# Expert-weight load schedule, padding split between two DMA queues, and the order of routing, bank use and first shared-expert turns

A Trainium2 kernel in raw Bass, reviewed for correctness before it was run.

## The reference

~~~python
import numpy as np
import jax
import jax.numpy as jnp
def _softmax(x, axis=-1):
    return jax.nn.softmax(x, axis=axis)
def _gelu(x):
    return jax.nn.gelu(x, approximate=True)
def _silu(x):
    return jax.nn.silu(x)
def _sigmoid(x):
    return jax.nn.sigmoid(x)
def _layernorm(x, axis=-1, eps=1e-05):
    m = jnp.mean(x, axis=axis, keepdims=True)
    v = jnp.var(x, axis=axis, keepdims=True)
    return (x - m) / jnp.sqrt(v + eps)
def _scatter_add(tgt, idx, src, axis=0):
    return tgt.at[idx].add(src)
def _segment_sum(src, seg, n):
    return jax.ops.segment_sum(src, seg, n)
kernel_name = 'mk_flamingo_gated_d1_seqx_r8_892359'
def setup_inputs(seed: int=0):
    np.random.seed(seed)
    _w = jnp.asarray
    def _rec_inputs():
        import jax
        import jax.numpy as jnp
        _rk = jax.random.key(seed)
        x = 0.5 + 0.2887 * jax.random.normal(jax.random.fold_in(_rk, 1), (4, 256, 256), jnp.float32)
        _lenS = 256 - jax.random.randint(jax.random.fold_in(_rk, 7), (4,), 0, max(1, 256 // 4) + 1, jnp.int32)
        _lenS2 = 256 - jax.random.randint(jax.random.fold_in(_rk, 8), (4,), 0, max(1, 256 // 4) + 1, jnp.int32)
        _ctx_512P = jax.random.normal(jax.random.fold_in(_rk, 11), (4, 16, 64), jnp.float32)
        _ctx_512c = jax.random.dirichlet(jax.random.fold_in(_rk, 511), 0.3 * jnp.ones((16,), jnp.float32), (4, 256))
        _ctx_512t = jnp.einsum('bsk,bkd->bsd', _ctx_512c, _ctx_512P)
        _ctx_512t = _ctx_512t * jax.lax.rsqrt(jnp.mean(jnp.square(_ctx_512t)) + 1e-12) * 0.953939
        ctx_512 = 7.22013e-05 + 1.00017 * (_ctx_512t + 0.3 * jax.random.normal(jax.random.fold_in(_rk, 611), (4, 256, 64), jnp.float32))
        _g = jax.random.normal(jax.random.fold_in(_rk, 9001), (2, 1), jnp.float32)
        _g = jnp.sign(_g) * jnp.maximum(jnp.abs(_g), 1.0) + (_g == 0) * 1.0
        g_xattn = _g[0]
        g_ffn = _g[1]
        return (x, ctx_512, g_xattn, g_ffn)
    x, ctx_512, g_xattn, g_ffn = _rec_inputs()
    def _L0_xattn_setup():
        import jax, jax.numpy as jnp
        import numpy as np
        P_ASEM = 0.6
        key = jax.random.key(seed)
        k1, k2, k3 = jax.random.split(key, 3)
        B, N, D = (8, 256, 64)
        x = jax.random.normal(k1, (B, N, D), dtype=jnp.float32)
        adj = jax.random.uniform(k2, (B, N, N), dtype=jnp.float32)
        bound = 1.0 / np.sqrt(2 * D)
        W = jax.random.uniform(k3, (1, 2 * D), dtype=jnp.float32, minval=-bound, maxval=bound)
        b = jnp.zeros((1,), dtype=jnp.float32)
        return {'x': x, 'adj': adj, 'W': W, 'b': b}
    _L0_xattn_all = _L0_xattn_setup()
    _L0_xattn_in = {k: v for k, v in _L0_xattn_all.items() if k in ('W', 'b')}
    del _L0_xattn_all
    def _L0_ffn_setup():
        import jax, jax.numpy as jnp
        import numpy as np
        H = 256
        M = 176
        E = 32
        TOPK = 6
        G = 8
        TOPK_G = 4
        SH = 2
        B, S = (1, 128)
        key = jax.random.key(seed)
        ks = jax.random.split(key, 9)
        sc = 0.02
        return {'x': jax.random.normal(ks[0], (B, S, H), dtype=jnp.float32), 'w_router': jax.random.normal(ks[1], (H, E), dtype=jnp.float32) * sc, 'corr_bias': jax.random.normal(ks[2], (E,), dtype=jnp.float32) * 0.1, 'gate_w': jax.random.normal(ks[3], (E, H, M), dtype=jnp.float32) * sc, 'up_w': jax.random.normal(ks[4], (E, H, M), dtype=jnp.float32) * sc, 'down_w': jax.random.normal(ks[5], (E, M, H), dtype=jnp.float32) * sc, 'sh_gate_w': jax.random.normal(ks[6], (H, M * SH), dtype=jnp.float32) * sc, 'sh_up_w': jax.random.normal(ks[7], (H, M * SH), dtype=jnp.float32) * sc, 'sh_down_w': jax.random.normal(ks[8], (M * SH, H), dtype=jnp.float32) * sc}
    _L0_ffn_all = _L0_ffn_setup()
    _L0_ffn_in = {k: v for k, v in _L0_ffn_all.items() if k in ('w_router', 'corr_bias', 'gate_w', 'up_w', 'down_w', 'sh_gate_w', 'sh_up_w', 'sh_down_w')}
    del _L0_ffn_all
    return {'x': x, 'ctx_512': ctx_512, 'g_xattn': g_xattn, 'g_ffn': g_ffn, 'L0_xattn_W': _L0_xattn_in['W'], 'L0_xattn_b': _L0_xattn_in['b'], 'L0_ffn_w_router': _L0_ffn_in['w_router'], 'L0_ffn_corr_bias': _L0_ffn_in['corr_bias'], 'L0_ffn_gate_w': _L0_ffn_in['gate_w'], 'L0_ffn_up_w': _L0_ffn_in['up_w'], 'L0_ffn_down_w': _L0_ffn_in['down_w'], 'L0_ffn_sh_gate_w': _L0_ffn_in['sh_gate_w'], 'L0_ffn_sh_up_w': _L0_ffn_in['sh_up_w'], 'L0_ffn_sh_down_w': _L0_ffn_in['sh_down_w']}
def reference(x, ctx_512, g_xattn, g_ffn, L0_xattn_W, L0_xattn_b, L0_ffn_w_router, L0_ffn_corr_bias, L0_ffn_gate_w, L0_ffn_up_w, L0_ffn_down_w, L0_ffn_sh_gate_w, L0_ffn_sh_up_w, L0_ffn_sh_down_w):
    import jax
    import jax.numpy as jnp
    def _L0_xattn_ref(x, adj, W, b):
        import jax, jax.numpy as jnp
        import numpy as np
        P_ASEM = 0.6
        D = x.shape[-1]
        Wi = W[:, :D]
        Wj = W[:, D:]
        si = jnp.einsum('bnd,d->bn', x, Wi[0])
        sj = jnp.einsum('bnd,d->bn', x, Wj[0])
        xij = jax.nn.sigmoid(si[:, :, None] + sj[:, None, :] + b[0])
        return P_ASEM * xij + (1.0 - P_ASEM) * adj
    def _L0_ffn_ref(x, w_router, corr_bias, gate_w, up_w, down_w, sh_gate_w, sh_up_w, sh_down_w):
        import jax, jax.numpy as jnp
        import numpy as np
        H = 256
        M = 176
        E = 32
        TOPK = 6
        G = 8
        TOPK_G = 4
        SH = 2
        B, S = (1, 128)
        b, s, h = x.shape
        xf = x.reshape(-1, h)
        T = xf.shape[0]
        logits = xf @ w_router
        scores = jax.nn.sigmoid(logits)
        sfc = scores + corr_bias
        grp = sfc.reshape(T, G, E // G)
        top2, _ = jax.lax.top_k(grp, 2)
        group_scores = top2.sum(-1)
        _, gidx = jax.lax.top_k(group_scores, TOPK_G)
        group_mask = jax.nn.one_hot(gidx, G, dtype=jnp.float32).sum(axis=1) > 0
        score_mask = jnp.repeat(group_mask, E // G, axis=1)
        masked = jnp.where(score_mask, sfc, -jnp.inf)
        _, topk_idx = jax.lax.top_k(masked, TOPK)
        topk_w = jnp.take_along_axis(scores, topk_idx, axis=1)
        combine = jnp.zeros((T, E), dtype=x.dtype).at[jnp.arange(T)[:, None], topk_idx].add(topk_w)
        g = jnp.einsum('th,ehm->etm', xf, gate_w)
        u = jnp.einsum('th,ehm->etm', xf, up_w)
        eo = jnp.einsum('etm,emh->eth', jax.nn.silu(g) * u, down_w)
        routed = jnp.einsum('te,eth->th', combine, eo)
        shared = jax.nn.silu(xf @ sh_gate_w) * (xf @ sh_up_w) @ sh_down_w
        return (routed + shared).reshape(b, s, h)
    x = x + jnp.tanh(g_xattn[0]) * _L0_xattn_ref(ctx_512, _layernorm(x, axis=-1), L0_xattn_W, L0_xattn_b)
    x = x + jnp.tanh(g_ffn[0]) * _L0_ffn_ref(_layernorm(x, axis=-1), L0_ffn_w_router, L0_ffn_corr_bias, L0_ffn_gate_w, L0_ffn_up_w, L0_ffn_down_w, L0_ffn_sh_gate_w, L0_ffn_sh_up_w, L0_ffn_sh_down_w)
    return x
_drawn_inputs = setup_inputs
def setup_inputs(seed=0):
    import zlib
    import numpy as np
    out = dict(_drawn_inputs(seed))
    spreads = {}
    factors = {'L0_ffn_w_router': 4.16,
     'L0_ffn_corr_bias': 3.511,
     'L0_ffn_gate_w': 2.938,
     'L0_ffn_up_w': 2.907,
     'L0_ffn_down_w': 2.915,
     'L0_ffn_sh_gate_w': 2.894,
     'L0_ffn_sh_up_w': 2.829,
     'L0_ffn_sh_down_w': 2.845}
    for name, (base, spread) in spreads.items():
        noise = np.random.default_rng([zlib.crc32(name.encode()), seed]).standard_normal(out[name].shape)
        drawn = base * np.exp(spread * noise) if base else spread * noise
        out[name] = jnp.asarray(drawn.astype(out[name].dtype))
    for name, factor in factors.items():
        out[name] = (out[name] * factor).astype(out[name].dtype)
    return out
~~~

## The kernel before

This version passed the check below.

~~~python
from contextlib import ExitStack
import concourse.bass as bass
from concourse import mybir
F32 = mybir.dt.float32
BF16 = mybir.dt.bfloat16
I32 = mybir.dt.int32
ALU = mybir.AluOpType
ACT = mybir.ActivationFunctionType
P = 128
P_ASEM = 0.6
EPS = 1e-5
TOPK = 6
GROUPS = 8
TOPK_GROUPS = 4
RING = 6
ABSENT = -3.0e38
CHOSEN = 3.0e38
BARRED = -1.0e30
def gated_xattn_moe(nc, x, ctx, g_xattn, g_ffn, w_adj, b_adj, w_router, corr_bias, gate_w, up_w, down_w,
                    sh_gate_w, sh_up_w, sh_down_w, out):
    B, N, H = x.shape
    D = ctx.shape[2]
    E, _, M = gate_w.shape
    T = B * N
    J = T // P
    HALVES = N // P
    K = H // P
    M2 = M - P
    SH = sh_gate_w.shape[1] // M
    PER = E // GROUPS
    PAIRS = T * TOPK
    TILES = (PAIRS - E) // P + E
    FULL, REST = TILES // RING, TILES % RING
    ROW = H + E + 1
    REGION = T + P
    IDLE = E * REGION
    GROUP = J // B
    SUMS = 2
    FIRST = E // 2
    ACT_PADS = J
    TABLE_TURN = 8
    UNITS = J * SH
    with ExitStack() as stack:
        def sb(name, shape, dt=F32):
            return stack.enter_context(nc.sbuf_tensor(name, shape, dt))
        def bank(name):
            return stack.enter_context(nc.psum_tensor(name, [P, 512], F32))
        def sem(name):
            return stack.enter_context(nc.semaphore(name))
        rows_dram = nc.dram_tensor("rows_dram", [IDLE + P, ROW], F32, kind="Internal").ap()
        sums_dram = [nc.dram_tensor(f"sum{i}_dram", [T + P, H], F32, kind="Internal").ap() for i in range(SUMS)]
        wgu = sb("wgu", [P, E, K, 2 * M])
        wd0 = sb("wd0", [P, E, H])
        wd1 = sb("wd1", [M2, E, H])
        sgu = sb("sgu", [P, SH, K, 2 * M])
        sd0 = sb("sd0", [P, SH, H])
        sd1 = sb("sd1", [M2, SH, H])
        xs = sb("xs", [P, J, H])
        rows = sb("rows", [P, J, ROW])
        xn = rows[:, :, 0:H]
        comb = rows[:, :, H:H + E]
        xnT = sb("xnT", [P, K, T])
        ctxT = xnT[0:D, 0, :]
        ident = sb("ident", [P, P])
        before = sb("before", [P, P], BF16)
        ones = sb("ones", [P, P], BF16)
        pad_rows = sb("pad_rows", [P, ROW])
        region = sb("region", [P, E])
        region_i = sb("region_i", [P, E], I32)
        part_i = sb("part_i", [P, 1], I32)
        part_f = sb("part_f", [P, 1])
        wij = sb("wij", [D, 2])
        wj_wide = sb("wj_wide", [D, P])
        badj = sb("badj", [P, 1])
        gates = sb("gates", [P, 2])
        tg = sb("tg", [P, 2])
        kx = sb("kx", [P, 2])
        cb = sb("cb", [P, E])
        wr = sb("wr", [P, K, E])
        stats = sb("stats", [P, J, 6])
        mv = sb("mv", [P, J, 2])
        rstd = sb("rstd", [P, J])
        rstd2 = sb("rstd2", [P, J])
        power = sb("power", [P, J])
        xa = sb("xa", [P, J])
        xc = sb("xc", [P, J])
        sib = sb("sib", [P, J])
        scores = sb("scores", [P, J, E])
        gkey = sb("gkey", [P, J, GROUPS + 8 - TOPK_GROUPS])
        gmark = sb("gmark", [P, J, GROUPS + 8 - TOPK_GROUPS])
        best = sb("best", [P, J, 8])
        key = sb("key", [P, J, E + 8 - TOPK])
        mark = sb("mark", [P, J, E + 8 - TOPK])
        chosen = sb("chosen", [P, J, E])
        chosen_b = sb("chosen_b", [P, J, E], BF16)
        cnt_i = sb("cnt_i", [P, 2, E], I32)
        ntile = sb("ntile", [P, E])
        tend = sb("tend", [P, E])
        tbase = sb("tbase", [P, E])
        zero_e = sb("zero_e", [P, E])
        row_i = sb("row_i", [P, J, 8], I32)
        past = sb("past", [P, E])
        cur = sb("cur", [P, E])
        tile_of = sb("tile_of", [P, 2])
        used = sb("used", [P, 1])
        tiles = sb("tiles", [2, P], I32)
        pad_at = sb("pad_at", [1, E], I32)
        idx = sb("idx", [P, RING], I32)
        wt = sb("wt", [P, RING])
        sg = sb("sg", [P, 2, M])
        h = sb("h", [P, 2, M])
        hT = sb("hT", [P, 2, 2, P])
        work = sb("work", [P, 4, H])
        rows_flat = rows[:, :, :].rearrange("p j c -> p (j c)")
        xg = rows_flat[:, 0:RING * ROW].rearrange("p (s c) -> p s c", s=RING)
        xT = rows_flat[:, RING * ROW:RING * ROW + 2 * H].rearrange("p (s k t) -> p s k t", s=2, k=K)
        sums = [w.rearrange("p (j c) -> p j c", c=H) for w in
                (rows_flat[:, 0:J * H], xnT[:, :, :].rearrange("p k t -> p (k t)"))]
        LAST_SUM = (TILES - 1) % SUMS
        ends = [(1 - LAST_SUM, sums[0]), (LAST_SUM, sums[1])]
        ctx_sb = work[:, 0:2, :].rearrange("p a (b d) -> p (a b) d", d=D)
        sig = work[:, 0:4, :]
        sfc = work[:, 0, :].rearrange("p (j e) -> p j e", e=E)
        y = xnT[:, :, :].rearrange("p k t -> p (k t)")[:, 0:RING * H].rearrange("p (s c) -> p s c", s=RING)
        scoresT = hT[0:E, :, :, :].rearrange("p a k t -> p (a k t)")[:, 0:GROUP * P]
        pair = chosen[:, :, :].rearrange("p j e -> p (j e)").rearrange("p (a b) -> p a b", a=4)
        pX = [bank(f"pX{i}") for i in range(2)]
        pG = [bank(f"pG{i}") for i in range(2)]
        pH = [bank(f"pH{i}") for i in range(2)]
        pY = [bank(f"pY{i}") for i in range(2)]
        sj_banks = [pG[0], pG[1], pY[0], pY[1]]
        xn_banks = [pX[0], pX[1], pG[0], pG[1]]
        si_bank, logit_bank, score_bank = pH[0], pH[0], pH[1]
        pos_banks = [pX[0], pX[1], pX[0], pX[1]]
        count_bank, table_bank = pX[0], pX[1]
        s_xin = [sem(f"s_xin{b}") for b in range(B)]
        s_ctx, s_small, s_cb, s_wr = sem("s_ctx"), sem("s_small"), sem("s_cb"), sem("s_wr")
        s_shw, s_expw = sem("s_shw"), [sem("s_expw0"), sem("s_expw1")]
        s_const, s_clear = sem("s_const"), sem("s_clear")
        s_dve = sem("s_dve")
        s_pool = sem("s_pool")
        s_table = sem("s_table")
        s_tanh, s_ctxT, s_ctxTc, s_wide, s_sj, s_sib = (sem(n) for n in
            ("s_tanh", "s_ctxT", "s_ctxTc", "s_wide", "s_sj", "s_sib"))
        s_var, s_rstd, s_sig, s_x1 = sem("s_var"), sem("s_rstd"), sem("s_sig"), sem("s_x1")
        s_xn, s_xnT, s_xnTc, s_logit, s_scoreT, s_scored, s_score = (sem(n) for n in
            ("s_xn", "s_xnT", "s_xnTc", "s_logit", "s_scoreT", "s_scored", "s_score"))
        s_chosen, s_pos, s_count, s_slot, s_tile_of, s_tableT, s_tiles, s_pad_at = (sem(n) for n in
            ("s_chosen", "s_pos", "s_count", "s_slot", "s_tile_of", "s_tableT", "s_tiles", "s_pad_at"))
        s_pads, s_scat = sem("s_pads"), sem("s_scat")
        s_gu, s_silu, s_h, s_hT, s_hTc, s_y, s_yc = (sem(n) for n in
            ("s_gu", "s_silu", "s_h", "s_hT", "s_hTc", "s_y", "s_yc"))
        s_xT, s_xTc, s_taken = sem("s_xT"), sem("s_xTc"), sem("s_taken")
        s_go = sem("s_go")
        s_load = [sem(f"s_load{i}") for i in range(RING)]
        s_add = [sem(f"s_add{i}") for i in range(RING)]
        s_sums = [[sem(f"s_sum{i}_{b}") for b in range(B)] for i in range(SUMS)]
        s_fin, s_out = sem("s_fin"), sem("s_out")
        x_rows = x.rearrange("b (h p) c -> p (b h) c", p=P)
        out_rows = out.rearrange("b (h p) c -> p (b h) c", p=P)
        block = stack.enter_context(nc.Block())
        def load_experts(eng, half):
            for e in range(half * FIRST, (half + 1) * FIRST, 4):
                for w, cols in ((gate_w, slice(0, M)), (up_w, slice(M, 2 * M))):
                    eng.dma_start(wgu[:, e:e + 4, :, cols].rearrange("p e k m -> p (e k) m"),
                                  w[e:e + 4].rearrange("e (k p) m -> p (e k) m", p=P)).then_inc(s_expw[half], 16)
                eng.dma_start(wd0[:, e:e + 4, :], down_w[e:e + 4, 0:P, :].rearrange("e p c -> p e c")).then_inc(s_expw[half], 16)
                eng.dma_start(wd1[:, e:e + 4, :], down_w[e:e + 4, P:M, :].rearrange("e p c -> p e c")).then_inc(s_expw[half], 16)
        @block.sync
        def _(sp):
            sp.dma_start(ctx_sb, ctx.rearrange("b (h p) d -> p (b h) d", p=P)).then_inc(s_ctx, 16)
            for b in range(B):
                sp.dma_start(xs[:, b * HALVES:(b + 1) * HALVES, :],
                             x_rows[:, b * HALVES:(b + 1) * HALVES, :]).then_inc(s_xin[b], 16)
            sp.dma_start(wr[:, :, :], w_router.rearrange("(k p) e -> p k e", p=P)).then_inc(s_wr, 16)
            for s in range(SH):
                cols = slice(s * M, (s + 1) * M)
                sp.dma_start(sgu[:, s, :, 0:M], sh_gate_w[:, cols].rearrange("(k p) m -> p k m", p=P)).then_inc(s_shw, 16)
                sp.dma_start(sgu[:, s, :, M:2 * M], sh_up_w[:, cols].rearrange("(k p) m -> p k m", p=P)).then_inc(s_shw, 16)
                sp.dma_start(sd0[:, s, :], sh_down_w[s * M:s * M + P, :]).then_inc(s_shw, 16)
                sp.dma_start(sd1[:, s, :], sh_down_w[s * M + P:(s + 1) * M, :]).then_inc(s_shw, 16)
            load_experts(sp, 0)
            load_experts(sp, 1)
            sp.wait_ge(s_const, 4)
            sp.dma_start(rows_dram[IDLE:IDLE + P, :], pad_rows[:, :]).then_inc(s_pads, 16)
            sp.wait_ge(s_pad_at, 1)
            with sp.Fori(0, (E - ACT_PADS) // 4) as q:
                for i in range(4):
                    at = sp.value_load(pad_at[0:1, bass.ds(q * 4 + i, 1)], min_val=0, max_val=IDLE - P)
                    sp.dma_start(rows_dram[bass.ds(at, P), :], pad_rows[:, :]).then_inc(s_pads, 16)
            sp.wait_ge(s_pads, 16 * (E + 1))
            sp.wait_ge(s_scat, 16 * J * TOPK)
            sp.wait_ge(s_tiles, 1)
            def load(t, s):
                at = sp.value_load(tiles[1:2, bass.ds(t, 1)], min_val=0, max_val=IDLE)
                sp.dma_start(xg[:, s, :], rows_dram[bass.ds(at, P), :]).then_inc(s_load[s], 16)
            def reload(i, s):
                t = i * RING + s
                sp.wait_ge(s_xT, t - (RING - 1))
                sp.wait_ge(s_taken, t - (RING - 1))
                load(t, s)
            for s in range(RING):
                load(s, s)
            with sp.Fori(1, FULL) as i:
                for s in range(RING):
                    reload(i, s)
            for s in range(REST):
                reload(FULL, s)
            sp.wait_ge(s_taken, TILES)
            sp.wait_ge(s_xTc, TILES)
            for i, into in ends:
                for s in range(i, RING, SUMS):
                    sp.wait_ge(s_add[s], 16 * (FULL + (s < REST)))
                for b in range(B):
                    js = slice(b * HALVES, (b + 1) * HALVES)
                    sp.dma_start(into[:, js, :],
                                 sums_dram[i][0:T, :].rearrange("(j p) c -> p j c", p=P)[:, js, :]).then_inc(s_sums[i][b], 16)
            for b in range(B):
                sp.wait_ge(s_fin, b + 1)
                sp.dma_start(out_rows[:, b * HALVES:(b + 1) * HALVES, :],
                             xs[:, b * HALVES:(b + 1) * HALVES, :]).then_inc(s_out, 16)
            sp.wait_ge(s_out, 16 * B)
        @block.gpsimd
        def _(pool):
            made = [0]
            def chain(ins):
                made[0] += 1
                ins.then_inc(s_pool, 1)
                pool.wait_ge(s_pool, made[0])
            chain(pool.memset(ident[:, :], 0.0))
            pool.affine_select(out=ident[:, :], in_=ident[:, :], compare_op=ALU.not_equal, fill=1.0,
                               base=0, pattern=[[-1, P]], channel_multiplier=1).then_inc(s_const, 1)
            pool.memset(power[:, :], -0.5)
            pool.memset(ones[:, :], 1.0).then_inc(s_const, 1)
            chain(pool.memset(before[:, :], 0.0))
            chain(pool.affine_select(out=before[:, :], in_=before[:, :], compare_op=ALU.is_ge, fill=1.0,
                                     base=0, pattern=[[-1, P]], channel_multiplier=1))
            pool.iota(part_i[:, :], pattern=[[0, 1]], base=0, channel_multiplier=1)
            chain(pool.iota(region_i[:, :], pattern=[[REGION, E]], base=1, channel_multiplier=0))
            pool.tensor_copy(region[:, :], region_i[:, :])
            pool.tensor_copy(part_f[:, :], part_i[:, :])
            pool.iota(rows[:, :, H + E:ROW].bitcast(I32).rearrange("p j o -> p (j o)"), pattern=[[P, J]], base=0,
                      channel_multiplier=1).then_inc(s_const, 1)
            chain(pool.memset(pad_rows[:, :], 0.0))
            chain(pool.iota(pad_rows[:, H + E:ROW].bitcast(I32), pattern=[[0, 1]], base=T, channel_multiplier=1))
            pool.sem_inc(s_const, 1)
            pool.wait_ge(s_var, 1)
            pool.tensor_tensor(out=rstd[:, :], in0=rstd[:, :], in1=power[:, :], op=ALU.pow).then_inc(s_rstd, 1)
            for b in range(B):
                g = slice(b * GROUP, (b + 1) * GROUP)
                pool.wait_ge(s_var, b + 2)
                pool.tensor_tensor(out=rstd2[:, g], in0=rstd2[:, g], in1=power[:, g], op=ALU.pow).then_inc(s_rstd, 1)
            for i in range(SUMS):
                pool.dma_start(sums_dram[i].rearrange("(j p) c -> p j c", p=P),
                               pad_rows[:, 0:H].unsqueeze(1).to_broadcast([P, J + 1, H])).then_inc(s_clear, 16)
            for j in range(J):
                pool.wait_ge(s_slot, j // GROUP + 1)
                for k in range(TOPK):
                    pool.indirect_dma_start(rows_dram[:, :], bass.IndirectOffsetOnAxis(ap=row_i[:, j, k:k + 1], axis=0),
                                            rows[:, j, :], None).then_inc(s_scat, 16)
            pool.wait_ge(s_clear, 16 * SUMS)
            def turn(i, s, first=False):
                t = i * RING + s
                if not first or s >= SUMS:
                    pool.wait_ge(s_add[(s - SUMS) % RING], 16 * i + (16 if s >= SUMS else 0))
                pool.wait_ge(s_yc, t + (J + 1))
                pool.sem_inc(s_go, 1)
                pool.indirect_dma_start(sums_dram[s % SUMS][:, :], bass.IndirectOffsetOnAxis(ap=idx[:, s:s + 1], axis=0),
                                        y[:, s, :], None, compute_op=ALU.add).then_inc(s_add[s], 16)
            for s in range(RING):
                turn(0, s, first=True)
            with pool.Fori(1, FULL) as i:
                for s in range(RING):
                    turn(i, s)
            for s in range(REST):
                turn(FULL, s)
        @block.scalar
        def _(act):
            for c in range(2):
                act.dma_start(wij[:, c:c + 1], w_adj[:, c * D:(c + 1) * D].rearrange("o d -> d o")).then_inc(s_small, 16)
            act.dma_start(gates[:, 0:1], g_xattn.partition_broadcast(P)).then_inc(s_small, 16)
            act.dma_start(gates[:, 1:2], g_ffn.partition_broadcast(P)).then_inc(s_small, 16)
            act.dma_start(badj[:, :], b_adj.partition_broadcast(P)).then_inc(s_small, 16)
            act.dma_start(cb[:, :], corr_bias.partition_broadcast(P)).then_inc(s_cb, 16)
            act.wait_ge(s_small, 80)
            nc.scalar.activation(tg[:, :], gates[:, :], ACT.Sigmoid).then_inc(s_table, 1)
            act.wait_ge(s_table, 1)
            nc.scalar.activation(tg[:, :], gates[:, :], ACT.Tanh).then_inc(s_tanh, 1)
            for c in range(2):
                act.wait_ge(s_ctxT, c + 1)
                nc.scalar.activation(ctxT[:, c * 512:(c + 1) * 512], pX[c][0:D, :], ACT.Copy).then_inc(s_ctxTc, 1)
            act.wait_ge(s_sib, 1)
            for j in range(J):
                nc.scalar.activation(xs[:, j, :], xs[:, j, :], ACT.Identity, scale=xa[:, j:j + 1],
                                     bias=xc[:, j:j + 1]).then_inc(s_sig, 1)
                if j % HALVES == 0:
                    act.wait_ge(s_sj, j // HALVES + 2)
                if j >= 4:
                    act.wait_ge(s_x1, j - 3)
                nc.scalar.activation(sig[:, j % 4, :], sj_banks[j // HALVES][:, 0:N], ACT.Sigmoid,
                                     bias=sib[:, j:j + 1]).then_inc(s_sig, 1)
            for b in range(B):
                for j in range(b * GROUP, (b + 1) * GROUP):
                    act.wait_ge(s_xnT, j + 1)
                    nc.scalar.activation(xnT[:, :, j * P:(j + 1) * P],
                                         xn_banks[j % 4][:, 0:K * P].rearrange("p (k t) -> p k t", k=K),
                                         ACT.Copy).then_inc(s_xnTc, 1)
                act.wait_ge(s_logit, b + 1)
                nc.scalar.activation(scoresT[:, :], logit_bank[0:E, 0:GROUP * P], ACT.Sigmoid).then_inc(s_scoreT, 1)
                act.wait_ge(s_scored, b + 1)
                nc.scalar.activation(scores[:, b * GROUP:(b + 1) * GROUP, :].rearrange("p j e -> p (j e)"),
                                     score_bank[:, 0:GROUP * E], ACT.Copy).then_inc(s_score, 1)
            def silu(n, par):
                act.wait_ge(s_gu, n + 1)
                nc.scalar.activation(sg[:, par, :], pG[par][:, 0:M], ACT.Silu).then_inc(s_silu, 1)
            for n in range(UNITS):
                silu(n, n % 2)
                if n >= UNITS - ACT_PADS:
                    e = E - UNITS + n
                    act.wait_ge(s_pad_at, 1)
                    at = act.value_load(pad_at[0:1, e:e + 1], min_val=0, max_val=IDLE - P)
                    act.dma_start(rows_dram[bass.ds(at, P), :], pad_rows[:, :]).then_inc(s_pads, 16)
            def copy_xT(t, par):
                act.wait_ge(s_xT, t + 1)
                nc.scalar.activation(xT[:, par, :, :].rearrange("p k t -> p (k t)"), pX[par][:, 0:K * P],
                                     ACT.Copy).then_inc(s_xTc, 1)
            def scale_y(t, s, reused, i):
                act.wait_ge(s_y, t + (J + 1))
                act.wait_ge(s_taken, t + 1)
                if reused:
                    act.wait_ge(s_add[s], i * 16)
                nc.scalar.activation(y[:, s, :], pY[s % 2][:, 0:H], ACT.Copy, scale=wt[:, s:s + 1]).then_inc(s_yc, 1)
            copy_xT(0, 0)
            copy_xT(1, 1)
            silu(UNITS, 0)
            def turn(i, s, left=RING, rounds=2):
                t = i * RING + s
                if left > 2:
                    copy_xT(t + 2, s % 2)
                if left > 1:
                    silu(t + (UNITS + 1), (s + 1) % 2)
                if s:
                    scale_y(t - 1, s - 1, rounds > 0, i)
                elif rounds:
                    scale_y(t - 1, RING - 1, rounds > 1, i - 1)
            for i in range(2):
                for s in range(RING):
                    turn(i, s, rounds=i)
            with act.Fori(2, FULL - 1) as i:
                for s in range(RING):
                    turn(i, s)
            for t in range((FULL - 1) * RING, TILES):
                turn(t // RING, t % RING, TILES - t)
            scale_y(TILES - 1, (TILES - 1) % RING, True, (TILES - 1) // RING)
        @block.tensor
        def _(pe):
            pe.wait_ge(s_const, 1)
            pe.wait_ge(s_ctx, 16)
            for j in range(J):
                ins = nc.tensor.transpose(pX[j // 4][0:D, (j % 4) * P:(j % 4 + 1) * P], ctx_sb[:, j, :], ident[:, :])
                if j % 4 == 3:
                    ins.then_inc(s_ctxT, 1)
            pe.wait_ge(s_small, 80)
            pe.wait_ge(s_wide, 1)
            pe.wait_ge(s_ctxTc, 2)
            for j in range(J):
                ins = nc.tensor.matmul(si_bank[:, j:j + 1], ctxT[:, j * P:(j + 1) * P], wij[:, 0:1], start=True, stop=True)
            ins.then_inc(s_sj, 1)
            for b in range(B):
                nc.tensor.matmul(sj_banks[b][:, 0:N], wj_wide[:, :],
                                 ctxT[:, b * N:(b + 1) * N], start=True, stop=True).then_inc(s_sj, 1)
            def router(b):
                for j in range(b * GROUP, (b + 1) * GROUP):
                    pe.wait_ge(s_xn, j + 1)
                    if j >= 4:
                        pe.wait_ge(s_xnTc, j - 3)
                    for k in range(K):
                        ins = nc.tensor.transpose(xn_banks[j % 4][:, k * P:(k + 1) * P], xn[:, j, k * P:(k + 1) * P], ident[:, :])
                    ins.then_inc(s_xnT, 1)
                pe.wait_ge(s_xnTc, (b + 1) * GROUP)
                for k in range(K):
                    ins = nc.tensor.matmul(logit_bank[0:E, 0:GROUP * P], wr[:, k, :],
                                           xnT[:, k, b * GROUP * P:(b + 1) * GROUP * P], start=(k == 0), stop=(k == K - 1))
                ins.then_inc(s_logit, 1)
                pe.wait_ge(s_scoreT, b + 1)
                if b:
                    pe.wait_ge(s_score, b)
                for g in range(GROUP):
                    ins = nc.tensor.transpose(score_bank[:, g * E:(g + 1) * E], scoresT[:, g * P:(g + 1) * P], ident[0:E, 0:E])
                ins.then_inc(s_scored, 1)
            def places(b):
                pe.wait_ge(s_chosen, b + 1)
                if b >= 2:
                    pe.wait_ge(s_slot, b - 1)
                mine = chosen_b[:, b * GROUP:(b + 1) * GROUP, :]
                place = pos_banks[b][:, 0:GROUP * E]
                nc.tensor.matmul(place, before[:, :], mine.rearrange("p j e -> p (j e)"), start=True, stop=False)
                for j in range(b * GROUP):
                    nc.tensor.matmul(place.rearrange("p (j e) -> p j e", e=E), ones[:, :],
                                     chosen_b[:, j:j + 1, :].to_broadcast([P, GROUP, E]), start=False, stop=False)
                for d in range(1, GROUP):
                    ins = nc.tensor.matmul(pos_banks[b][:, d * E:GROUP * E], ones[:, :],
                                           mine[:, 0:GROUP - d, :].rearrange("p j e -> p (j e)"),
                                           start=False, stop=(d == GROUP - 1))
                ins.then_inc(s_pos, 1)
            def gate_up(n, par, left, w):
                for k in range(K):
                    ins = nc.tensor.matmul(pG[par][:, 0:2 * M], left(k), w(k), start=(k == 0), stop=(k == K - 1))
                ins.then_inc(s_gu, 1)
            def turn_h(n, par):
                pe.wait_ge(s_h, n + 1)
                nc.tensor.transpose(pH[par][:, 0:P], h[:, par, 0:P], ident[:, :])
                nc.tensor.transpose(pH[par][0:M2, P:2 * P], h[:, par, P:M], ident[:, :]).then_inc(s_hT, 1)
            def down(n, par, bank, w0, w1, start, stop):
                nc.tensor.matmul(bank[:, 0:H], hT[:, par, 0, :], w0, start=start, stop=False)
                ins = nc.tensor.matmul(bank[:, 0:H], hT[0:M2, par, 1, :], w1, start=False, stop=stop)
                if stop:
                    ins.then_inc(s_y, 1)
            def shared_gate_up(n):
                gate_up(n, n % 2, lambda k: xnT[:, k, (n // SH) * P:(n // SH + 1) * P], lambda k: sgu[:, n % SH, k, :])
            def shared_down(n):
                j, part = n // SH, n % SH
                if part == 0 and j >= 2:
                    pe.wait_ge(s_yc, j - 1)
                down(n, n % 2, pY[j % 2], sd0[:, part, :], sd1[:, part, :], part == 0, part == SH - 1)
            def shared_turn(n):
                if n + 1 < UNITS:
                    shared_gate_up(n + 1)
                turn_h(n, n % 2)
                if n:
                    shared_down(n - 1)
            pe.wait_ge(s_wr, 16)
            for b in range(B - 1):
                router(b)
            pe.wait_ge(s_const, 3)
            places(0)
            router(B - 1)
            pe.wait_ge(s_shw, 16 * 4 * SH)
            shared_gate_up(0)
            for b in range(1, B):
                shared_turn(b - 1)
                places(b)
            pe.wait_ge(s_slot, B - 1)
            for j in range(J):
                ins = nc.tensor.matmul(count_bank[:, 0:E], ones[:, :], chosen_b[:, j, :], start=(j == 0), stop=(j == J - 1))
            ins.then_inc(s_count, 1)
            for n in range(B - 1, TABLE_TURN):
                shared_turn(n)
            pe.wait_ge(s_tile_of, 1)
            nc.tensor.transpose(table_bank[0:2, 0:P], tile_of[:, :], ident[:, :]).then_inc(s_tableT, 1)
            for n in range(TABLE_TURN, UNITS):
                shared_turn(n)
            pe.wait_ge(s_hTc, UNITS)
            shared_down(UNITS - 1)
            pe.wait_ge(s_tiles, 1)
            def transpose_x(s, rounds, par):
                pe.wait_ge(s_load[s], 16 * rounds)
                for k in range(K):
                    ins = nc.tensor.transpose(pX[par][:, k * P:(k + 1) * P], xg[:, s, k * P:(k + 1) * P], ident[:, :])
                ins.then_inc(s_xT, 1)
            def routed_gate_up(t, par, e):
                pe.wait_ge(s_xTc, t + 1)
                gate_up(None, par, lambda k: xT[:, par, k, :], lambda k: wgu[:, bass.ds(e, 1), k, :])
            pe.wait_ge(s_expw[0], 16 * FIRST)
            def look_up(t):
                return pe.value_load(tiles[0:1, bass.ds(t, 1)], min_val=0, max_val=E - 1)
            transpose_x(0, 1, 0)
            transpose_x(1, 1, 1)
            e_first = look_up(0)
            routed_gate_up(0, 0, e_first)
            def routed_down(t, par, e):
                down(t + UNITS, par, pY[par], wd0[:, bass.ds(e, 1), :], wd1[:, bass.ds(e, 1), :], True, True)
            def iteration(i, first=False, tiles=None):
                before_e = None if first else look_up(i * RING - 1)
                e = look_up(i * RING)
                for s in range(tiles or RING):
                    left = tiles - s if tiles else RING
                    t = i * RING + s
                    e_next = None
                    if left > 2:
                        transpose_x((s + 2) % RING, i + (s + 2) // RING + 1, s % 2)
                    if left > 1:
                        e_next = look_up(t + 1)
                        routed_gate_up(t + 1, (s + 1) % 2, e_next)
                    turn_h(t + UNITS, s % 2)
                    if before_e is not None:
                        routed_down(t - 1, (s + 1) % 2, before_e)
                    before_e, e = e, e_next
                return before_e
            early = (FIRST - 1) // RING
            iteration(0, first=True)
            with pe.Fori(1, early) as i:
                iteration(i)
            pe.wait_ge(s_expw[1], 16 * FIRST)
            with pe.Fori(early, FULL - 1) as i:
                iteration(i)
            e_last = iteration(FULL - 1, tiles=RING + REST)
            pe.wait_ge(s_hTc, TILES + UNITS)
            pe.wait_ge(s_yc, TILES - 2 + J)
            routed_down(TILES - 1, (TILES - 1) % 2, e_last)
        @block.vector
        def _(dve):
            made = [0]
            V = nc.vector
            def link(ins):
                made[0] += 1
                ins.then_inc(s_dve, 1)
                dve.wait_ge(s_dve, made[0])
            dve.wait_ge(s_small, 80)
            V.tensor_copy(wj_wide[:, :], wij[:, 1:2].to_broadcast([D, P])).then_inc(s_wide, 1)
            V.memset(gkey[:, :, :], ABSENT)
            V.memset(key[:, :, :], ABSENT)
            V.memset(zero_e[:, :], 0.0)
            for j in range(J):
                if j % HALVES == 0:
                    dve.wait_ge(s_xin[j // HALVES], 16)
                ins = V.bn_stats(stats[:, j, :], xs[:, j, :])
            link(ins)
            for j in range(J):
                ins = V.bn_aggr(mv[:, j, :], stats[:, j, :])
            link(ins)
            V.tensor_scalar(rstd[:, :], mv[:, :, 1], EPS, None, ALU.add).then_inc(s_var, 1)
            dve.wait_ge(s_tanh, 1)
            V.tensor_scalar(kx[:, 0:1], tg[:, 0:1], 1.0 - P_ASEM, None, ALU.mult)
            link(V.tensor_scalar(kx[:, 1:2], tg[:, 0:1], P_ASEM, None, ALU.mult))
            dve.wait_ge(s_rstd, 1)
            link(V.tensor_scalar(xa[:, :], rstd[:, :], kx[:, 0:1], None, ALU.mult))
            link(V.scalar_tensor_tensor(xc[:, :], mv[:, :, 0], -1.0, xa[:, :], op0=ALU.mult, op1=ALU.mult))
            link(V.tensor_scalar(xa[:, :], xa[:, :], 1.0, None, ALU.add))
            dve.wait_ge(s_sj, 1)
            V.tensor_scalar(sib[:, :], si_bank[:, 0:J], badj[:, 0:1], None, ALU.add).then_inc(s_sib, 1)
            def norm_group(b):
                dve.wait_ge(s_rstd, b + 2)
                for j in range(b * GROUP, (b + 1) * GROUP):
                    V.tensor_scalar(xn[:, j, :], xs[:, j, :], mv[:, j, 0:1], rstd2[:, j:j + 1],
                                    ALU.subtract, ALU.mult).then_inc(s_xn, 1)
            for b in range(B):
                js = range(b * GROUP, (b + 1) * GROUP)
                for j in js:
                    dve.wait_ge(s_sig, 2 * j + 2)
                    ins = V.scalar_tensor_tensor(xs[:, j, :], sig[:, j % 4, :], kx[:, 1:2], xs[:, j, :],
                                                 op0=ALU.mult, op1=ALU.add).then_inc(s_x1, 1)
                dve.wait_ge(s_x1, js.stop)
                for j in js:
                    ins = V.bn_stats(stats[:, j, :], xs[:, j, :])
                link(ins)
                for j in js:
                    ins = V.bn_aggr(mv[:, j, :], stats[:, j, :])
                link(ins)
                V.tensor_scalar(rstd2[:, js.start:js.stop], mv[:, js.start:js.stop, 1], EPS, None, ALU.add).then_inc(s_var, 1)
                if b:
                    norm_group(b - 1)
            norm_group(B - 1)
            dve.wait_ge(s_cb, 16)
            dve.wait_ge(s_const, 4)
            def choose(js, marks, keys, n, top):
                for j in js:
                    ins = V.max(best[:, j, :], keys[:, j, 0:n])
                link(ins)
                link(V.memset(best[:, js.start:js.stop, top:8], ABSENT))
                for j in js:
                    ins = V.match_replace(out=marks[:, j, :], in_to_replace=best[:, j, :], in_values=keys[:, j, :],
                                          imm_value=CHOSEN)
                link(ins)
            def choose_experts(b):
                js = range(b * GROUP, (b + 1) * GROUP)
                g = slice(js.start, js.stop)
                dve.wait_ge(s_score, b + 1)
                link(V.tensor_tensor(sfc[:, g, :], scores[:, g, :],
                                     cb[:, :].unsqueeze(1).to_broadcast([P, GROUP, E]), ALU.add))
                four = sfc[:, g, :].rearrange("p j (g e) -> p (j g) e", e=PER)
                a, c, d, f = (pair[:, i, g.start * GROUPS:g.stop * GROUPS] for i in range(4))
                V.tensor_tensor(a, four[:, :, 0], four[:, :, 1], ALU.max)
                V.tensor_tensor(c, four[:, :, 0], four[:, :, 1], ALU.min)
                V.tensor_tensor(d, four[:, :, 2], four[:, :, 3], ALU.max)
                link(V.tensor_tensor(f, four[:, :, 2], four[:, :, 3], ALU.min))
                link(V.tensor_tensor(c, c, f, ALU.max))
                link(V.tensor_tensor(f, a, d, ALU.min))
                V.tensor_tensor(a, a, d, ALU.max)
                link(V.tensor_tensor(c, c, f, ALU.max))
                link(V.tensor_tensor(gkey[:, g, 0:GROUPS], a.rearrange("p (j g) -> p j g", g=GROUPS),
                                     c.rearrange("p (j g) -> p j g", g=GROUPS), ALU.add))
                choose(js, gmark, gkey, GROUPS, TOPK_GROUPS)
                link(V.tensor_scalar(gmark[:, g, 0:GROUPS], gmark[:, g, 0:GROUPS], CHOSEN, BARRED, ALU.is_lt, ALU.mult))
                for j in js:
                    ins = V.tensor_tensor(key[:, j, 0:E].rearrange("p (g e) -> p g e", e=PER),
                                          sfc[:, j, :].rearrange("p (g e) -> p g e", e=PER),
                                          gmark[:, j, 0:GROUPS].unsqueeze(2).to_broadcast([P, GROUPS, PER]), ALU.add)
                link(ins)
                choose(js, mark, key, E, TOPK)
                V.tensor_scalar(chosen_b[:, g, :], mark[:, g, 0:E], CHOSEN, None, ALU.is_equal).then_inc(s_chosen, 1)
                link(V.tensor_scalar(chosen[:, g, :], mark[:, g, 0:E], CHOSEN, None, ALU.is_equal))
                V.scalar_tensor_tensor(comb[:, g, :], scores[:, g, :], tg[:, 1:2], chosen[:, g, :],
                                       op0=ALU.mult, op1=ALU.mult)
            def choose_rows(b):
                js = range(b * GROUP, (b + 1) * GROUP)
                g = slice(js.start, js.stop)
                dve.wait_ge(s_pos, b + 1)
                link(V.tensor_tensor(mark[:, g, 0:E], pos_banks[b][:, 0:GROUP * E].rearrange("p (j e) -> p j e", e=E),
                                     region[:, :].unsqueeze(1).to_broadcast([P, GROUP, E]), ALU.add))
                link(V.tensor_tensor(mark[:, g, 0:E], mark[:, g, 0:E], chosen[:, g, :], ALU.mult))
                for j in js:
                    ins = V.max(best[:, j, :], mark[:, j, 0:E])
                link(ins)
                V.tensor_scalar(row_i[:, g, :], best[:, g, :], -1.0, None, ALU.add).then_inc(s_slot, 1)
            def gate(n, par):
                dve.wait_ge(s_silu, n + 1)
                V.tensor_tensor(h[:, par, :], sg[:, par, :], pG[par][:, M:2 * M], ALU.mult).then_inc(s_h, 1)
            def copy_hT(n, par):
                dve.wait_ge(s_hT, n + 1)
                V.tensor_copy(hT[:, par, 0, :], pH[par][:, 0:P])
                V.tensor_copy(hT[0:M2, par, 1, :], pH[par][0:M2, P:2 * P]).then_inc(s_hTc, 1)
            def shared_out(j):
                dve.wait_ge(s_y, j + 1)
                V.scalar_tensor_tensor(xs[:, j, :], pY[j % 2][:, 0:H], tg[:, 1:2], xs[:, j, :],
                                       op0=ALU.mult, op1=ALU.add).then_inc(s_yc, 1)
            def shared_turn(n):
                copy_hT(n, n % 2)
                if n + 1 < UNITS:
                    gate(n + 1, (n + 1) % 2)
                if n >= SH + 1 and (n - 1) % SH == 0:
                    shared_out((n - 1) // SH - 1)
            choose_experts(0)
            choose_rows(0)
            gate(0, 0)
            for b in range(1, B):
                choose_experts(b)
                shared_turn(b - 1)
                choose_rows(b)
            dve.wait_ge(s_const, 4)
            dve.wait_ge(s_count, 1)
            link(V.tensor_copy(ntile[:, :], count_bank[:, 0:E]))
            V.scalar_tensor_tensor(pad_at[0:1, :], ntile[0:1, :], -1.0, region[0:1, :],
                                   op0=ALU.add, op1=ALU.add).then_inc(s_pad_at, 1)
            for n in range(B - 1, TABLE_TURN - 1):
                shared_turn(n)
            link(V.tensor_scalar(cnt_i[:, 0, :], ntile[:, :], float(P - 1), None, ALU.add))
            link(V.tensor_scalar(cnt_i[:, 1, :], cnt_i[:, 0, :], P.bit_length() - 1, None, ALU.logical_shift_right))
            link(V.tensor_scalar(ntile[:, :], cnt_i[:, 1, :], 1.0, None, ALU.max))
            link(V.tensor_tensor_scan(tend[:, :], ntile[:, :], zero_e[:, :], 0.0, ALU.add, ALU.add))
            link(V.tensor_tensor(tbase[:, :], tend[:, :], ntile[:, :], ALU.subtract))
            link(V.tensor_scalar(past[:, :], tend[:, :], part_f[:, 0:1], None, ALU.is_le))
            link(V.tensor_scalar(cur[:, :], tbase[:, :], part_f[:, 0:1], None, ALU.is_le))
            link(V.tensor_tensor(cur[:, :], cur[:, :], past[:, :], ALU.subtract))
            link(V.reduce_sum(used[:, :], cur[:, :], axis=mybir.AxisListType.X))
            link(V.reduce_sum(tile_of[:, 0:1], past[:, :], axis=mybir.AxisListType.X))
            link(V.tensor_scalar(tile_of[:, 0:1], tile_of[:, 0:1], float(E - 1), None, ALU.min))
            link(V.scalar_tensor_tensor(tbase[:, :], tbase[:, :], -float(P), region[:, :], op0=ALU.mult, op1=ALU.add))
            link(V.tensor_tensor(cur[:, :], cur[:, :], tbase[:, :], ALU.mult))
            link(V.reduce_sum(tile_of[:, 1:2], cur[:, :], axis=mybir.AxisListType.X))
            link(V.tensor_scalar(part_f[:, :], part_f[:, :], float(P), -float(IDLE + 1), ALU.mult, ALU.add))
            link(V.scalar_tensor_tensor(tile_of[:, 1:2], used[:, :], part_f[:, 0:1], tile_of[:, 1:2],
                                        op0=ALU.mult, op1=ALU.add))
            V.tensor_scalar(tile_of[:, 1:2], tile_of[:, 1:2], float(IDLE), None, ALU.add).then_inc(s_tile_of, 1)
            for n in range(TABLE_TURN - 1, TABLE_TURN + 1):
                shared_turn(n)
            dve.wait_ge(s_tableT, 1)
            V.tensor_copy(tiles[:, :], table_bank[0:2, 0:P]).then_inc(s_tiles, 1)
            dve.wait_ge(s_tiles, 1)
            for n in range(TABLE_TURN + 1, UNITS):
                shared_turn(n)
            shared_out(J - 1)
            def take(t, s, rounds, used=True):
                e = dve.value_load(tiles[0:1, bass.ds(t, 1)], min_val=0, max_val=E - 1)
                dve.wait_ge(s_load[s], 16 * rounds)
                V.tensor_copy(wt[:, s:s + 1], xg[:, s, bass.ds(e + H, 1)])
                if used:
                    dve.wait_ge(s_add[s], 16 * rounds - 16)
                V.tensor_copy(idx[:, s:s + 1], xg[:, s, H + E:ROW].bitcast(I32)).then_inc(s_taken, 1)
            take(0, 0, 1, used=False)
            gate(UNITS, 0)
            take(1, 1, 1, used=False)
            def turn(i, s, left=RING, first=False):
                t = i * RING + s
                copy_hT(t + UNITS, s % 2)
                if left > 1:
                    gate(t + (UNITS + 1), (s + 1) % 2)
                if left > 2:
                    take(t + 2, (s + 2) % RING, i + (s + 2) // RING + 1, used=not first or s + 2 >= RING)
            for s in range(RING):
                turn(0, s, first=True)
            with dve.Fori(1, FULL - 1) as i:
                for s in range(RING):
                    turn(i, s)
            for t in range((FULL - 1) * RING, TILES):
                turn(t // RING, t % RING, TILES - t)
            for i, routed in ends:
                for b in range(B):
                    js = slice(b * HALVES, (b + 1) * HALVES)
                    dve.wait_ge(s_sums[i][b], 16)
                    ins = V.tensor_tensor(xs[:, js, :], xs[:, js, :], routed[:, js, :], ALU.add)
                    if i == LAST_SUM:
                        ins.then_inc(s_fin, 1)
                if i != LAST_SUM:
                    link(ins)
_INS = ['x', 'ctx_512', 'g_xattn', 'g_ffn', 'L0_xattn_W', 'L0_xattn_b', 'L0_ffn_w_router', 'L0_ffn_corr_bias',
        'L0_ffn_gate_w', 'L0_ffn_up_w', 'L0_ffn_down_w', 'L0_ffn_sh_gate_w', 'L0_ffn_sh_up_w', 'L0_ffn_sh_down_w']
_OUTS = [((4, 256, 256), 'float32')]
def kernel(**inputs):
    import numpy as _np
    import concourse.bacc as _bacc
    from concourse import mybir as _mybir
    from concourse.bass_utils import run_bass_kernel_spmd as _run
    nc = _bacc.Bacc("TRN2", target_bir_lowering=False, num_devices=1)
    arrays, args = {}, []
    for name in _INS:
        a = _np.ascontiguousarray(inputs[name])
        arrays[f"in_{name}_dram"] = a
        args.append(nc.dram_tensor(f"in_{name}_dram", a.shape, _mybir.dt.from_np(a.dtype), kind="ExternalInput").ap())
    for i, (shape, dtype) in enumerate(_OUTS):
        dt = _mybir.dt.from_np(_np.dtype(dtype))
        args.append(nc.dram_tensor(f"out_{i}_dram", shape, dt, kind="ExternalOutput").ap())
    gated_xattn_moe(nc, *args)
    r = _run(nc, [arrays], core_ids=[0])
    got = tuple(r.results[0][f"out_{i}_dram"] for i in range(len(_OUTS)))
    return got[0]
~~~

## The change

The change shortens the path from the router to the first routed tile. Weights for the first 20 experts are still loaded up front, and the other 12 load DMAs are interleaved with the first ring reloads, so row loads no longer queue behind all the weights. Placement for groups 0 and 1 moves to the `pY` banks, so group 0's can run before the last router groups without sharing a bank with them. ScalarE takes 12 of the 32 padding stores instead of 8.

~~~diff
--- before.py
+++ after.py
@@ -35,10 +35,11 @@
     REGION = T + P
     IDLE = E * REGION
     GROUP = J // B
     SUMS = 2
-    FIRST = E // 2
-    ACT_PADS = J
+    FIRST = E * 5 // 8
+    LATE = 1 + (E - FIRST) // RING
+    ACT_PADS = 12
     TABLE_TURN = 8
     UNITS = J * SH
     with ExitStack() as stack:
         def sb(name, shape, dt=F32):
@@ -130,9 +131,9 @@
         pY = [bank(f"pY{i}") for i in range(2)]
         sj_banks = [pG[0], pG[1], pY[0], pY[1]]
         xn_banks = [pX[0], pX[1], pG[0], pG[1]]
         si_bank, logit_bank, score_bank = pH[0], pH[0], pH[1]
-        pos_banks = [pX[0], pX[1], pX[0], pX[1]]
+        pos_banks = [pY[0], pY[1], pX[0], pX[1]]
         count_bank, table_bank = pX[0], pX[1]
         s_xin = [sem(f"s_xin{b}") for b in range(B)]
         s_ctx, s_small, s_cb, s_wr = sem("s_ctx"), sem("s_small"), sem("s_cb"), sem("s_wr")
         s_shw, s_expw = sem("s_shw"), [sem("s_expw0"), sem("s_expw1")]
@@ -158,15 +159,19 @@
         s_fin, s_out = sem("s_fin"), sem("s_out")
         x_rows = x.rearrange("b (h p) c -> p (b h) c", p=P)
         out_rows = out.rearrange("b (h p) c -> p (b h) c", p=P)
         block = stack.enter_context(nc.Block())
-        def load_experts(eng, half):
-            for e in range(half * FIRST, (half + 1) * FIRST, 4):
-                for w, cols in ((gate_w, slice(0, M)), (up_w, slice(M, 2 * M))):
-                    eng.dma_start(wgu[:, e:e + 4, :, cols].rearrange("p e k m -> p (e k) m"),
-                                  w[e:e + 4].rearrange("e (k p) m -> p (e k) m", p=P)).then_inc(s_expw[half], 16)
-                eng.dma_start(wd0[:, e:e + 4, :], down_w[e:e + 4, 0:P, :].rearrange("e p c -> p e c")).then_inc(s_expw[half], 16)
-                eng.dma_start(wd1[:, e:e + 4, :], down_w[e:e + 4, P:M, :].rearrange("e p c -> p e c")).then_inc(s_expw[half], 16)
+        def load_expert_weights(eng, n):
+            e = n // 4 * 4
+            if n % 4 < 2:
+                w, cols = ((gate_w, slice(0, M)), (up_w, slice(M, 2 * M)))[n % 4]
+                ins = eng.dma_start(wgu[:, e:e + 4, :, cols].rearrange("p e k m -> p (e k) m"),
+                                    w[e:e + 4].rearrange("e (k p) m -> p (e k) m", p=P))
+            elif n % 4 == 2:
+                ins = eng.dma_start(wd0[:, e:e + 4, :], down_w[e:e + 4, 0:P, :].rearrange("e p c -> p e c"))
+            else:
+                ins = eng.dma_start(wd1[:, e:e + 4, :], down_w[e:e + 4, P:M, :].rearrange("e p c -> p e c"))
+            ins.then_inc(s_expw[0 if e < FIRST else 1], 16)
         @block.sync
         def _(sp):
             sp.dma_start(ctx_sb, ctx.rearrange("b (h p) d -> p (b h) d", p=P)).then_inc(s_ctx, 16)
             for b in range(B):
@@ -178,10 +183,10 @@
                 sp.dma_start(sgu[:, s, :, 0:M], sh_gate_w[:, cols].rearrange("(k p) m -> p k m", p=P)).then_inc(s_shw, 16)
                 sp.dma_start(sgu[:, s, :, M:2 * M], sh_up_w[:, cols].rearrange("(k p) m -> p k m", p=P)).then_inc(s_shw, 16)
                 sp.dma_start(sd0[:, s, :], sh_down_w[s * M:s * M + P, :]).then_inc(s_shw, 16)
                 sp.dma_start(sd1[:, s, :], sh_down_w[s * M + P:(s + 1) * M, :]).then_inc(s_shw, 16)
-            load_experts(sp, 0)
-            load_experts(sp, 1)
+            for n in range(FIRST):
+                load_expert_weights(sp, n)
             sp.wait_ge(s_const, 4)
             sp.dma_start(rows_dram[IDLE:IDLE + P, :], pad_rows[:, :]).then_inc(s_pads, 16)
             sp.wait_ge(s_pad_at, 1)
             with sp.Fori(0, (E - ACT_PADS) // 4) as q:
@@ -200,9 +205,13 @@
                 sp.wait_ge(s_taken, t - (RING - 1))
                 load(t, s)
             for s in range(RING):
                 load(s, s)
-            with sp.Fori(1, FULL) as i:
+            for i in range(1, LATE):
+                for s in range(RING):
+                    reload(i, s)
+                    load_expert_weights(sp, FIRST + (i - 1) * RING + s)
+            with sp.Fori(LATE, FULL) as i:
                 for s in range(RING):
                     reload(i, s)
             for s in range(REST):
                 reload(FULL, s)
@@ -389,10 +398,8 @@
                     ins = nc.tensor.transpose(score_bank[:, g * E:(g + 1) * E], scoresT[:, g * P:(g + 1) * P], ident[0:E, 0:E])
                 ins.then_inc(s_scored, 1)
             def places(b):
                 pe.wait_ge(s_chosen, b + 1)
-                if b >= 2:
-                    pe.wait_ge(s_slot, b - 1)
                 mine = chosen_b[:, b * GROUP:(b + 1) * GROUP, :]
                 place = pos_banks[b][:, 0:GROUP * E]
                 nc.tensor.matmul(place, before[:, :], mine.rearrange("p j e -> p (j e)"), start=True, stop=False)
                 for j in range(b * GROUP):
@@ -429,23 +436,25 @@
                 turn_h(n, n % 2)
                 if n:
                     shared_down(n - 1)
             pe.wait_ge(s_wr, 16)
-            for b in range(B - 1):
+            for b in range(2):
                 router(b)
             pe.wait_ge(s_const, 3)
             places(0)
-            router(B - 1)
+            for b in range(2, B):
+                router(b)
+            places(1)
             pe.wait_ge(s_shw, 16 * 4 * SH)
             shared_gate_up(0)
-            for b in range(1, B):
-                shared_turn(b - 1)
+            for b in range(2, B):
+                shared_turn(b - 2)
                 places(b)
             pe.wait_ge(s_slot, B - 1)
             for j in range(J):
                 ins = nc.tensor.matmul(count_bank[:, 0:E], ones[:, :], chosen_b[:, j, :], start=(j == 0), stop=(j == J - 1))
             ins.then_inc(s_count, 1)
-            for n in range(B - 1, TABLE_TURN):
+            for n in range(B - 2, TABLE_TURN):
                 shared_turn(n)
             pe.wait_ge(s_tile_of, 1)
             nc.tensor.transpose(table_bank[0:2, 0:P], tile_of[:, :], ident[:, :]).then_inc(s_tableT, 1)
             for n in range(TABLE_TURN, UNITS):
@@ -490,9 +499,9 @@
             early = (FIRST - 1) // RING
             iteration(0, first=True)
             with pe.Fori(1, early) as i:
                 iteration(i)
-            pe.wait_ge(s_expw[1], 16 * FIRST)
+            pe.wait_ge(s_expw[1], 16 * (E - FIRST))
             with pe.Fori(early, FULL - 1) as i:
                 iteration(i)
             e_last = iteration(FULL - 1, tiles=RING + REST)
             pe.wait_ge(s_hTc, TILES + UNITS)
@@ -549,9 +558,8 @@
                 link(ins)
                 V.tensor_scalar(rstd2[:, js.start:js.stop], mv[:, js.start:js.stop, 1], EPS, None, ALU.add).then_inc(s_var, 1)
                 if b:
                     norm_group(b - 1)
-            norm_group(B - 1)
             dve.wait_ge(s_cb, 16)
             dve.wait_ge(s_const, 4)
             def choose(js, marks, keys, n, top):
                 for j in js:
@@ -620,20 +628,23 @@
                     gate(n + 1, (n + 1) % 2)
                 if n >= SH + 1 and (n - 1) % SH == 0:
                     shared_out((n - 1) // SH - 1)
             choose_experts(0)
+            norm_group(B - 1)
             choose_rows(0)
+            choose_experts(1)
+            choose_rows(1)
             gate(0, 0)
-            for b in range(1, B):
+            for b in range(2, B):
                 choose_experts(b)
-                shared_turn(b - 1)
+                shared_turn(b - 2)
                 choose_rows(b)
             dve.wait_ge(s_const, 4)
             dve.wait_ge(s_count, 1)
             link(V.tensor_copy(ntile[:, :], count_bank[:, 0:E]))
             V.scalar_tensor_tensor(pad_at[0:1, :], ntile[0:1, :], -1.0, region[0:1, :],
                                    op0=ALU.add, op1=ALU.add).then_inc(s_pad_at, 1)
-            for n in range(B - 1, TABLE_TURN - 1):
+            for n in range(B - 2, TABLE_TURN - 1):
                 shared_turn(n)
             link(V.tensor_scalar(cnt_i[:, 0, :], ntile[:, :], float(P - 1), None, ALU.add))
             link(V.tensor_scalar(cnt_i[:, 1, :], cnt_i[:, 0, :], P.bit_length() - 1, None, ALU.logical_shift_right))
             link(V.tensor_scalar(ntile[:, :], cnt_i[:, 1, :], 1.0, None, ALU.max))
~~~

## The check

The check is the build for the chip, then a run in the instruction-level simulator with its race detector on. The run must end, and the outputs must be finite and agree with the reference within bounds. The ways it can end:

A. it passes
B. a data race: two accesses to the same memory (SBUF, PSUM or DRAM) that nothing orders, a PSUM bank conflict among them
C. a semaphore race: a wait that different increments can meet, or an increment or clear that is not ordered with a wait and can change what the wait sees
D. deadlock or hang: instructions wait on each other for ever, whether the build finds the cycle, the simulator stops, or the run times out
E. NaN or inf turns up in an output or on the way
F. wrong values: finite, but they differ from the reference by more than the check allows
G. a read of memory that was never written or still holds another tile's data, or an access out of bounds
H. the build refuses the kernel: no space, an operand or instruction that the hardware rules do not allow, or a check of the builder such as low-precision accumulation
I. the chip stops the program with an error

## The review, before the run

Constants: E=32, J=8, B=4, GROUP=2, RING=6, TILES=79, FULL=13, REST=1, UNITS=16, FIRST=20, LATE=3.

**Split weight load (least trusted).** `range(FIRST)` gives n=0..19, so e is 0,4,8,12,16 with four DMAs each. That is 20 increments of 16 on `s_expw[0]`, and PE waits for `16 * FIRST` = 320. The unrolled loop runs i=1,2 and s=0..5, giving n=20..31 and e=20,24,28. That is 12 DMAs, and PE waits for `16 * (E - FIRST)` = 192. Both waits ask for the full total, which the Trainium skill's DMA page says is the only value that proves all data landed.

PE reads before the second wait: `early` = 19//6 = 3, so iterations 0 to 2 run first, and their last gate/up is tile 18. `tile_of` counts experts with `tend <= t`, and `ntile` is at least 1, so tile t has an expert no larger than t. Expert 18 is below 20, so no late weight is read early.

Deadlock: the last late DMA follows `reload(2, 5)`, t=17, which needs `s_xT` and `s_taken` at 12. PE transposes tile 11 in iteration 1, and DVE takes it in turn 9. Neither depends on `s_expw[1]`. Tiles 18 and 19, which iteration 2 transposes, are reloaded by `Fori(LATE, FULL)` from i=3, behind DMAs already issued. No cycle.

**`pos_banks` on pY.** `pY` earlier holds `sj_banks[2]` and `sj_banks[3]`, read by ScalarE. `places(0)` waits for `s_chosen`, which DVE raises only after waiting for `s_sig` 16, so those reads are finished. The next writer of `pY[0]` is `shared_down(0)` in PE `shared_turn(1)`, behind `turn_h(1)` and `s_h` >= 2. DVE raises that in `gate(1)`, after `choose_rows(0)` and `choose_rows(1)`, whose PSUM reads are linked. `pY[1]` is next written by `shared_down(2)`, behind `s_h` >= 4. The open `pY[0]` accumulation is not disturbed, because `places(2)` and `places(3)` use pX.

**Removed `s_slot` wait in `places`.** The four groups now use four different banks. `places(2)` and `places(3)` write pX after `router(3)` has waited for `s_xnTc` 8. `count_bank` (`pX[0]`) follows `s_slot` 3, hence the read in `choose_rows(2)`. `table_bank` (`pX[1]`) follows `s_tile_of`, after `choose_rows(3)`. The bank × quadrant collision rule of the skill's PSUM page is kept.

**Reordered PE and DVE streams.** PE runs router 0,1, places 0, router 2,3, places 1. `places(0)` needs `choose_experts(0)`, which needs `s_score` 1, already reachable from `router(0)`. `router(2)` needs `norm_group(2)`, done in the DVE loop. `router(3)` needs `norm_group(3)`, placed after `choose_experts(0)` and before the `s_pos` wait. `choose_experts(1)` needs `s_score` 2, from `router(1)`. No cycle.

**`pair` over `chosen`.** `choose_experts(1)` overwrites half of `chosen` row 0, but `choose_rows(0)` still precedes it. Every later group keeps this order.

**Turn counts.** PE runs turns 0,1, then 2..7, then 8..15. DVE runs 0,1, then 2..6, then 7,8, then 9..15. Each unit appears once in both.

**Pads.** SP covers e=0..19 in five trips; ScalarE covers n=4..15, e=20..31. With the idle region that makes 33 stores, matching `16 * (E + 1)`. ScalarE's wait on `s_pad_at` comes after `silu(4)`; DVE needs only units 0 to 2 before raising it. `pad_at` tops out at 31·1152+1024 = 36736 = `IDLE - P`.

**Other buffers.** `scoresT` over `hT` is safe: DVE writes `hT` after `s_hT` 1, which follows `router(3)`'s transposes. `xn` rows 6,7 are written before `s_slot` 4 releases their scatter. `score_bank` is reused by `turn_h(1)` only after `silu(1)`, behind ScalarE's last score copy. Arithmetic, dtypes and shapes are unchanged, and each new PSUM user starts with `start=True` over its whole range.

Chances: A 91%, B 3%, C 1%, D 2%, E 0.5%, F 1%, G 0.5%, H 0.5%, I 0.5%.

Forecast: A.

## The result

The version passed the check.

## Which parts matter

Each of these was run through the same check:

- the change without its part at lines 204 to 394 (from `with sp.Fori(1, FULL) as i:`) of the kernel before: deadlocked ("DeadlockException: Deadlock detected! / simulate(): machine quiescent with 8 timeline(s) still parked — deadlock: /   core 0 I-1134: parked on SemWait { wait: SyncWait { sync_type: semaphore, id: 150, ant_name: Some("s_xT"), wait_mode: sem_ge_reg, wait_value: None, wait_reg: Some("Activation_tmp_1131") }, receive_overhead_ns: 8 }")
- the change without its part at lines 447 to 494 (from `for n in range(B - 1, TABLE_TURN):`) of the kernel before: failed with a data race ("PsumBankConflict: PSUM bank conflict (core 0): PE WRITE(pG0) and the earlier Activation READ(pG0) both use PSUM bank 2, partitions 0-31, and nothing orders them: the earlier instruction is Activation instruction #45 and engine PE is only synchronized with Activation instructions through #44. Two engines may not access one 2048-byte PSUM bank within the same 32-partition quadrant at the same time, reads included and whether or not their bytes overlap (here partitions 0-127 on Activation and 0-127 on PE): the bank is one single-ported RAM per partition and")

## Why

The version passed. Two runs with a part left out decide two of the places below. The others rest on the code alone.

**Late expert weights.** `FIRST` is 20, so the up-front loop `for n in range(FIRST):` gives 20 DMAs on `s_expw[0]`, and PE waits for `16 * FIRST`. The loop `for i in range(1, LATE):` has two trips of six slots. It issues n = 20 to 31, twelve DMAs, and PE waits for `16 * (E - FIRST)` = 192.

- Before that wait, PE runs iterations 0 to 2. The last gate/up among them is tile 18.
- Every `ntile` is at least 1, so tile t has an expert no larger than t, and expert 18 belongs to the first 20.

The run without lines 204 to 394 loses the late loads, so nothing increments `s_expw[1]`.

- In PE's code the wait on `s_expw[1]` stands before `with pe.Fori(early, FULL - 1) as i:`. By then PE has transposed tiles 0 to 19, and `s_xT` is 20.
- ScalarE's turn 18 is trip i = 3, s = 0 of its `Fori(2, FULL - 1)`. It calls `copy_xT(20)`, which waits for 21. PE would raise that only past its own wait.
- The printed park on `s_xT`, with a register value, agrees. PE's park comes from the code, because the text prints one of eight timelines.

That run also put back the two `s_slot` waits in `places`. By the code they are already met when reached, since `shared_turn(0)` waits for `gate(0)`, which follows `choose_rows(1)`. The run does not test their removal separately.

A small slip would be another `FIRST`. With 24, `(E - FIRST) // RING` is 1, so six of eight late loads would be issued and PE would hang (not run).

**Turn numbering on PE.** The early turns are now 0 and 1, so the next loop must be `for n in range(B - 2, TABLE_TURN):`. The run without lines 447 to 494 starts it at 3 and skips turn 2.

- In the full version `turn_h(2)` waits for `s_h` 3, so `silu(2)` and `gate(2)` have read `pG[0]`. Only then does turn 3 write it with `shared_gate_up(4)`.
- Without turn 2, PE's last `s_h` wait before that write is 2, which covers ScalarE's reads through `silu(1)` and not `silu(2)`. The wait for `s_slot` 3 does not help, because `choose_rows(2)` comes before `gate(2)` on DVE.
- The reported conflict on `pG0` is this write against ScalarE's read.

The same part restores `16 * FIRST` = 320 on `s_expw[1]`, against 192 available. By the code that wait could not be met, but PE would not reach it: without turn 2, `turn_h(3)` waits for `s_h` 4, which `gate(3)` raises after `copy_hT(2)`, and `copy_hT(2)` waits for the `s_hT` 3 that `turn_h(3)` would raise. The run stopped before either.

**Placement banks.** PE now runs `router(2)` after `places(0)`, and `router(2)` writes `pX[0]` and `pX[1]`. With the old list, group 0's places would sit in `pX[0]`. `norm_group(2)` releases that router before `choose_rows(0)` reads, so nothing would order the two (not run). `pos_banks = [pY[0], pY[1], pX[0], pX[1]]` avoids this. The first later writer of `pY[0]`, `shared_down(0)`, follows `s_h` 2, which DVE raises after both early `choose_rows`. Groups 2 and 3 write pX after `router(3)` has waited for all eight `s_xnTc`.

**`norm_group(B - 1)`.** On DVE it stands before `choose_rows(0)`. On PE, `router(3)` stands before `places(1)`. Placed after `choose_rows(1)`, it would hang: DVE would wait for `places(1)`, and `router(3)` would wait for `s_xn` 7 (not run).

The evidence does not settle whether the kernel became faster, nor does it test the bank list, the DVE order or the pad split by removal.

## On a chip

No run on a chip and no timing is shown, so any gain from the new load order stays open. The waits on `s_expw` ask for the full total, which the skill's DMA page says is the only value that proves all data landed. The skill's PSUM page says that two engines in one bank × quadrant at the same time raise an error and can give wrong data, so the bank order matters there as well; the code's semaphores provide it.

## The review in hindsight

The forecast was right. The step that decided it was counting both halves of the weight load (20 and 12 increments), together with the bound that tile t has an expert no larger than t. The run without the late loads shows how much that count carries: it deadlocks.

The bank walk over `pY` and `pX` was also done with named waits, and it included the open accumulation in `pY[0]` between turns.

There is one real gap. The review wrote "Each unit appears once in both." and left it there. It checked the turn numbers for completeness, but did not say that each turn's `s_h` wait also orders the reuse of `pG`. The run with turn 2 skipped failed on exactly that bank. The code shows it: `gate_up` contains no wait on the bank's readers, and for unit 4's write `turn_h(2)` is the one earlier wait that covers `silu(2)` and `gate(2)`.

## What to carry to other kernels

When loads move from one block into loop trips, count the DMAs actually issued against the wait, and check which index the consumer can reach before that wait. When unrolled turns are renumbered across engines, check every loop that continues the numbering: a skipped turn can also drop the wait that protects a PSUM bank the next turn rewrites. For each bank writer without a wait of its own, name the earlier wait that covers the last reader on each engine.
